# A change to a kernel

A Trainium2 kernel in raw Bass. Each change is traced through the code before it is run; then its result is given, and at the end why.

## The inputs

From the reference program:

~~~python
kernel_name = 'mk_sandwich_d1_jaxref_r4_8ac30d'
~~~

The reference program's inputs, by name, type and shape:

~~~text
L0_attn_x: float32 [4, 512, 512]
L0_attn_Wq: float32 [16, 32, 32]
L0_attn_Wdkv: float32 [16, 128, 32]
L0_attn_Wuk: float32 [16, 128, 32]
L0_attn_Wuv: float32 [16, 128, 32]
L0_attn_ln_g: float32 [16, 128]
L0_attn_ln_b: float32 [16, 128]
L0_attn_Wo_h: float32 [16, 32, 32]
L0_attn_Wo: float32 [512, 512]
L0_attn_bo: float32 [512]
L0_ffn_w_gate: int8 [512, 2048]
L0_ffn_w_up: int8 [512, 2048]
L0_ffn_w_down: int8 [2048, 512]
L0_ffn_s_gate: float32 [2048]
L0_ffn_s_up: float32 [2048]
L0_ffn_s_down: float32 [512]
~~~

## The kernel

This version passes the check below. Parts that the changes do not touch are left out, as marked.

~~~python
import math
from contextlib import ExitStack
import concourse.bass as bass
from concourse import mybir
P = 128
BATCH, SEQ, EMB = 4, 512, 512
HEADS, HD, LAT = 16, 32, 128
INTER = 2048
TOKENS = BATCH * SEQ
TILES = TOKENS // P
SEQ_TILES = SEQ // P
UNITS = BATCH * HEADS
GROUPS = EMB // P
GH = P // HD
ITILES = INTER // P
CHUNK = 512
CTILES = CHUNK // P
STACK = 3 * HD
EPS = 1e-5
VH = HD + 1
VW = 2 * VH
X2_SCALE = 2048.0
KEY_BOUND = 256.0
VALUE_BOUND = 2048.0
LATENT_MAX = 11.5
FUSE_BOUND = 32000.0
RAW_BOUND = 2.0 ** 16
NEG = -1e30
SETUP_PE = ["mean", "wukT", "wuvT", "vecT", "bdqT", "bdoT", "A", "U", "G", "M", "N", "keybound", "keybias",
            "vb", "valuebound", "woT0", "woT1", "woT2", "woT3", "fuseT", "fuseall", "bo"]
SETUP_DVE = ["ones", "bdzero", "gmnzero", "Wc", "wukT", "vecT", "bdqT", "gA", "bA", "absA", "gU", "bU",
             "absU", "bounds", "G", "M", "N", "keybias", "vb", "fusemax", "fusered", "fusescale", "bo", "done"]
SETUP_ACT = ["wuvT", "bdoT", "woT0", "woT1", "woT2", "woT3"]
def nth(order, name):
    return order.index(name) + 1
class Step:
    def __init__(self, unit, loop, const):
        self.unit, self.loop, self.const = unit, loop, const
    def minus(self, lag):
        return Step(self.unit, self.loop, self.const - lag)
    def times(self, k, plus=0):
        whole = k * self.const + plus
        return whole if self.loop is None else self.loop * (k * self.unit) + whole
    @property
    def parity(self):
        return self.const % 2
    @property
    def batch(self):
        q = self.const // self.unit
        return q if self.loop is None else self.loop + q
    @property
    def sub(self):
        return self.const % self.unit
def wait(eng, sem, value):
    if isinstance(value, int) and value <= 0:
        return
    eng.wait_ge(sem, value)
def wait_apart(eng, sem, value, tally):
    if isinstance(value, int) and value <= 0:
        return
    eng.wait_ge(sem, value)
    eng.sem_inc(tally, 1)
def pipelined(eng, n, unit, stages, peel=4):
    deepest = max(lag for lag, _ in stages)
    def step(s, base):
        for lag, fn in stages:
            at = s.minus(lag)
            if base is None or 0 <= base - lag < n:
                fn(at)
    for s in range(peel):
        step(Step(unit, None, s), s)
    with eng.Fori(peel // unit, n // unit) as loop:
        for u in range(unit):
            step(Step(unit, loop, u), None)
    for s in range(n, n + deepest):
        step(Step(unit, None, s), s)
def block_kernel(nc, x, Wq, Wdkv, Wuk, Wuv, ln_g, ln_b, Wo_h, Wo, bo, w_gate, w_up, w_down,
                 s_gate, s_up, s_down, out):
    f32, f16, bf16 = mybir.dt.float32, mybir.dt.float16, mybir.dt.bfloat16
    ALU, ACT, AX = mybir.AluOpType, mybir.ActivationFunctionType, mybir.AxisListType
    ctx = ExitStack()
    with ctx:
        def sb(name, shape, dt):
            return ctx.enter_context(nc.sbuf_tensor(name, shape, dt))
        def sem(name):
            return ctx.enter_context(nc.semaphore(name))
# ... lines 87 to 97 left out
        small = sb("small", [P, 2, 96], f32)
        negmax = sb("negmax", [P, 2, SEQ_TILES, HD], f16)
        rowmax = sb("rowmax", [P, 2, SEQ_TILES], f32)
        rsum = sb("rsum", [P, SEQ_TILES], f32)
        scratch = sb("scratch", [P, 64], f32)
        GMN = sb("GMN", [P, GROUPS, 3, P], f32)
# ... lines 104 to 107 left out
        TMP = sb("TMP", [P, 10 * EMB], f32)
        Q = sb("Q", [P, UNITS * SEQ_TILES * STACK], f16)
        K = sb("K", [P, UNITS * SEQ_TILES * STACK], f16)
        V = sb("V", [P, UNITS * SEQ_TILES * VW], f16)
        O = sb("O", [P, UNITS * SEQ_TILES * HD], f32)
        qst = Q[:, :].rearrange("p (n s c) -> p n s c", s=SEQ_TILES, c=STACK)
        kst = K[:, :].rearrange("p (n s c) -> p n s c", s=SEQ_TILES, c=STACK)
        vst = V[:, :].rearrange("p (n s c) -> p n s c", s=SEQ_TILES, c=VW)
        ost = O[:, :].rearrange("p (n s c) -> p n s c", s=SEQ_TILES, c=HD)
        def carve(t, start, shape, dt=f32):
            n = math.prod(shape)
            words = n if dt == f32 else n // 2
            v = t[:, start:start + words] if t.dtype == f32 else t[:, 2 * start:2 * (start + words)].bitcast(f32)
            v = v if dt == f32 else v.bitcast(dt)
            names = "abcd"[:len(shape)]
            return v.rearrange(f"p ({' '.join(names)}) -> p {' '.join(names)}",
                               **{k: s for k, s in zip(names[1:], shape[1:])}) if len(shape) > 1 else v
        wdkv_sb = carve(O, 0, [EMB])
# ... lines 126 to 137 left out
        gA, bA, absA, gU, bU, absU = (carve(V, EMB * n, [EMB]) for n in range(6))
        p_x = carve(TMP, 0, [2, EMB])
        p_ln = carve(TMP, 1024, [2, EMB])
        p_xT = carve(TMP, 2048, [2, GROUPS, P])
        p_prod = carve(TMP, 3072, [GROUPS, P])
        p_key = carve(TMP, 3584, [2, EMB])
        p_value = carve(TMP, 4608, [EMB])
        gmn_flat = GMN[:, :, :, :].rearrange("p g m c -> p (g m c)")
        prob = carve(TMP, 0, [2, 1280])
        prob_parts = carve(TMP, 2560, [2, 2, 1280], f16)
        qk = gmn_flat[:, 0:1024].bitcast(f16).rearrange("p (b a t) -> p b a t", b=2, a=2)
        causal = gmn_flat[:, 1024:1024 + SEQ]
        o_x = carve(TMP, 0, [2, EMB])
        o_in = carve(TMP, 1024, [2, EMB])
        o_T = carve(TMP, 2048, [2, GROUPS, P])
        o_y = carve(TMP, 3072, [2, EMB])
        o_x2 = gmn_flat[:, 0:EMB]
        o_parts = gmn_flat[:, EMB:3 * EMB].bitcast(f16).rearrange("p (b h c) -> p b h c", b=2, h=2)
        w_gu = V[:, 0:2 * GROUPS * INTER].rearrange("p (m k n) -> p m k n", m=2, k=GROUPS)
        x2T = K[:, 0:2 * GROUPS * TOKENS].rearrange("p (h k t) -> p (h k) t", h=2, k=GROUPS)
        fused = Q[:, 0:2 * ITILES * CHUNK].rearrange("p (h i t) -> p h i t", h=2, i=ITILES)
        w_dn = Q[:, 2 * ITILES * CHUNK:3 * ITILES * CHUNK].rearrange("p (i n) -> p i n", i=ITILES)
        f_silu = carve(TMP, 0, [2, CHUNK])
        f_prod = carve(TMP, 1024, [2, CHUNK])
        f_y = carve(TMP, 2048, [2, EMB])
        f_out = WoT[:, :, :]
        SCORE_AT = [(2, 384), (3, 0), (2, 0), (1, 0)]
        SHIFTED_AT = [(4, 0), (5, 0), (6, 0), (5, 384)]
        PROB_AT = [0, 512, 1024, 896]
        PS = ctx.enter_context(nc.psum_tensor("PS", [P, 8, 512], f32))
        def bank(n):
            return PS[:, n, :]
        def bank16(n):
            return PS[:, n, :].bitcast(f16)
        def by_head(ap):
            return ap.rearrange("p (h c) -> p h c", c=HD)
        tally = sem("tally")
        consts_ready = sem("consts_ready")
        wdkv_in = sem("wdkv_in")
        heads_in = sem("heads_in")
        vecs_in = sem("vecs_in")
        blockdiag_in = sem("blockdiag_in")
        wo_in = sem("wo_in")
        rows_in = sem("rows_in")
        setup_pe = sem("setup_pe")
        setup_dve = sem("setup_dve")
        setup_act = sem("setup_act")
        setup_chain = sem("setup_chain")
        p_x_in = [sem("p_x_in_even"), sem("p_x_in_odd")]
        p_stats_chain = sem("p_stats_chain")
        p_stats = sem("p_stats")
        p_pool_chain = sem("p_pool_chain")
        p_rstd = sem("p_rstd")
        p_ln_ready = sem("p_ln_ready")
        p_hi_ready = sem("p_hi_ready")
        p_lo_ready = sem("p_lo_ready")
        p_T_done = sem("p_T_done")
        p_xT_ready = sem("p_xT_ready")
        p_G_done = sem("p_G_done")
        p_MN_done = sem("p_MN_done")
        p_prod_ready = sem("p_prod_ready")
        p_var_done = sem("p_var_done")
        p_var_eps = sem("p_var_eps")
        p_root_ready = sem("p_root_ready")
        p_newton_chain = sem("p_newton_chain")
        p_key_raw = sem("p_key_raw")
        p_key_ready = sem("p_key_ready")
        p_khi_ready = sem("p_khi_ready")
        p_klo_ready = sem("p_klo_ready")
        p_value_ready = sem("p_value_ready")
        p_vhi_ready = sem("p_vhi_ready")
        p_vlo_ready = sem("p_vlo_ready")
        projected = sem("projected")
        att_consts = sem("att_consts")
        key_rows = sem("key_rows")
        att_mask = sem("att_mask")
        stack_T = sem("stack_T")
        stack_ready = sem("stack_ready")
        scores_done = sem("scores_done")
        max_done = sem("max_done")
        negmax_chain = sem("negmax_chain")
        negmax_ready = sem("negmax_ready")
        negmax_T = sem("negmax_T")
        negmax_stacked = sem("negmax_stacked")
        shifted_done = sem("shifted_done")
        prob_ready = sem("prob_ready")
        prob_hi_ready = sem("prob_hi_ready")
        prob_lo_ready = sem("prob_lo_ready")
        pv_done = sem("pv_done")
        rsum_ready = sem("rsum_ready")
        o_stored = sem("o_stored")
        attended = sem("attended")
        o_x_in = [sem("o_x_in_even"), sem("o_x_in_odd")]
        o_staged = sem("o_staged")
        o_T_done = sem("o_T_done")
        o_T_ready = sem("o_T_ready")
        o_proj_done = sem("o_proj_done")
        o_y_chain = sem("o_y_chain")
        o_y_stats = sem("o_y_stats")
        o_y_pool = sem("o_y_pool")
        o_y_rstd = sem("o_y_rstd")
        o_y_ln = sem("o_y_ln")
        o_x1_chain = sem("o_x1_chain")
        o_x1_stats = sem("o_x1_stats")
        o_x1_pool = sem("o_x1_pool")
        o_x1_rstd = sem("o_x1_rstd")
        o_x2_ready = sem("o_x2_ready")
        o_hi_ready = sem("o_hi_ready")
        o_lo_ready = sem("o_lo_ready")
        o_x2T_done = sem("o_x2T_done")
        o_x2T_ready = sem("o_x2T_ready")
        wffn_in = sem("wffn_in")
# ... lines 250 to 266 left out
        PRIMED = 2
# ... lines 268 to 270 left out
        def heads_of(t, stack, lo, hi):
            return stack[:, bass.ds(t.batch * HEADS, HEADS), t.sub, lo:hi]
        def arrived(eng, sems, t):
            eng.wait_ge(sems[t.parity], half(t))
        def half(t):
            whole = 16 * (t.const // 2 + 1)
            return whole if t.loop is None else t.loop * (8 * t.unit) + whole
        def across(r):
            return r.unsqueeze(2).to_broadcast([P, HEADS, HD])
        block = ctx.enter_context(nc.Block())
        @block.sync
        def _(sp):
# ... lines 283 to 289 left out
            for a in range(GH):
                for dst, w in ((bdq, Wq), (bdo, Wo_h)):
                    sp.dma_start(dst[HD * a:HD * a + HD, :, HD * a:HD * a + HD],
                                 w.rearrange("(g a) i j -> a i g j", a=GH)[a]).then_inc(blockdiag_in, 16)
            sp.dma_start(wo_nat, Wo.rearrange("(m p) n -> p m n", p=P)).then_inc(wo_in, 16)
            sp.dma_start(bo_all[:, :], bo.partition_broadcast(P)).then_inc(rows_in, 16)
            sp.dma_start(sdown[:, :], s_down.partition_broadcast(P)).then_inc(rows_in, 16)
            def load_x(dst, sems, used, t):
                wait(sp, used, t.times(1, -1))
                sp.dma_start(dst[:, t.parity, :], x_tiles[:, bass.ds(t.times(1), 1), :]
                             .rearrange("p a e -> p (a e)")).then_inc(sems[t.parity], 16)
            pipelined(sp, TILES, 4, [(0, lambda t: load_x(p_x, p_x_in, p_ln_ready, t))])
            sp.wait_ge(attended, 4)
            pipelined(sp, TILES, 4, [(0, lambda t: load_x(o_x, o_x_in, o_x1_stats, t))])
            sp.sem_inc(chunk_stored, 1)
            with sp.Fori(0, BATCH) as c:
# ... lines 306 to 313 left out
        def _(pool):
# ... lines 315 to 335 left out
            def x_scale(t):
                rstd(small[:, t.parity, :], p_stats, p_ln_ready, p_pool_chain, p_rstd, t)
            def x_low(t):
                pool.wait_ge(p_hi_ready, t.times(1, 1))
                pool.tensor_tensor(heads_of(t, qst, HD, 2 * HD), by_head(p_ln[:, t.parity, :]),
                                   heads_of(t, qst, 0, HD), ALU.subtract).then_inc(p_lo_ready, 1)
            def key_bias(t):
                pool.wait_ge(p_key_raw, t.times(1, 1))
                pool.tensor_tensor(p_key[:, t.parity, :], p_key[:, t.parity, :], keybias[:, :], ALU.add)\
                    .then_inc(p_key_ready, 1)
            pool.wait_ge(consts_ready, 9)
            def value_low(t):
                pool.wait_ge(p_vhi_ready, t.times(1, 1))
                pool.tensor_tensor(heads_of(t, vst, VH, VH + HD), by_head(p_value), heads_of(t, vst, 0, HD),
                                   ALU.subtract).then_inc(p_vlo_ready, 1)
            pipelined(pool, TILES, 4, [(0, x_scale), (0, x_low), (2, key_bias), (2, value_low)])
            pool.wait_ge(p_vlo_ready, TILES)
            pool.sem_inc(projected, 1)
            pool.wait_ge(projected, 4)
            pool.memset(causal, 0.0).then_inc(att_consts, 1)
            pool.wait_ge(att_consts, 1)
            pool.affine_select(out=causal[:, SEQ - P:], in_=causal[:, SEQ - P:], compare_op=ALU.is_ge, fill=NEG,
                               base=0, pattern=[[-1, P]], channel_multiplier=1).then_inc(att_mask, 1)
            def prob_low(h):
                pool.wait_ge(prob_hi_ready, h.times(1, 1))
                pool.tensor_tensor(prob_parts[:, h.parity, 1, :], prob[:, h.parity, :],
                                   prob_parts[:, h.parity, 0, :], ALU.subtract).then_inc(prob_lo_ready, 1)
            pipelined(pool, UNITS, 2, [(0, prob_low)], peel=6)
            pool.wait_ge(prob_lo_ready, UNITS)
            pool.sem_inc(attended, 1)
            pool.wait_ge(attended, 4)
# ... lines 367 to 369 left out
            def y_scale(t):
                rstd(small[:, t.parity, :], o_y_stats, o_y_ln, o_y_pool, o_y_rstd, t)
            def x1_scale(t):
                rstd(small[:, t.parity, 32:], o_x1_stats, o_x2_ready, o_x1_pool, o_x1_rstd, t, gain=X2_SCALE)
            def x2_low(t):
                pool.wait_ge(o_hi_ready, t.times(1, 1))
                pool.tensor_tensor(o_parts[:, t.parity, 1, :], o_x2, o_parts[:, t.parity, 0, :], ALU.subtract)\
                    .then_inc(o_lo_ready, 1)
            pipelined(pool, TILES, 4, [(2, x1_scale), (1, y_scale), (2, x2_low)])
            pool.wait_ge(o_lo_ready, TILES)
            pool.sem_inc(mixed, 1)
# ... lines 381 to 403 left out
        def _(act):
            for name, n, dst in (("wuvT", 2, wuvT), ("bdoT", 4, bdoT)):
                act.wait_ge(setup_pe, nth(SETUP_PE, name))
                act.activation(dst.rearrange("p g c -> p (g c)"), bank(n), ACT.Copy).then_inc(setup_act, 1)
            act.wait_ge(setup_dve, nth(SETUP_DVE, "bounds"))
            for k in range(GROUPS):
                act.wait_ge(setup_pe, nth(SETUP_PE, f"woT{k}"))
                act.activation(WoT[:, k, :], bank(6 + k % 2), ACT.Copy, scale=kscale[:, 3:4]).then_inc(setup_act, 1)
            def ln(t):
                st = small[:, t.parity, :]
                act.wait_ge(p_rstd, t.times(1, 1))
                wait(act, p_lo_ready, t.times(1, -1))
                wait(act, p_T_done, t.times(1, -1))
                act.activation(p_ln[:, t.parity, :], p_x[:, t.parity, :], ACT.Identity,
                               scale=st[:, 9:10], bias=st[:, 10:11]).then_inc(p_ln_ready, 1)
                act.wait_ge(p_ln_ready, t.times(1, 1))
                act.activation(heads_of(t, qst, 0, HD), by_head(p_ln[:, t.parity, :]), ACT.Copy)\
                    .then_inc(p_hi_ready, 1)
            def xT(t):
                act.wait_ge(p_T_done, t.times(1, 1))
                wait(act, p_prod_ready, t.times(1, -1))
                wait(act, p_MN_done, t.times(1, -1))
                act.activation(p_xT[:, t.parity, :, :].rearrange("p g c -> p (g c)"), bank(0), ACT.Copy)\
                    .then_inc(p_xT_ready, 1)
            def root(t):
                st = small[:, t.parity, 16:]
                act.wait_ge(p_var_eps, t.times(1, 1))
                act.activation(st[:, 16:32], st[:, 0:16], ACT.Sqrt).then_inc(p_root_ready, 1)
            def key_high(t):
                act.wait_ge(p_key_ready, t.times(1, 1))
                act.activation(heads_of(t, kst, 0, HD), by_head(p_key[:, t.parity, :]), ACT.Copy)\
                    .then_inc(p_khi_ready, 1)
            def value_high(t):
                act.wait_ge(p_value_ready, t.times(1, 1))
                act.activation(heads_of(t, vst, 0, HD), by_head(p_value), ACT.Copy).then_inc(p_vhi_ready, 1)
            pipelined(act, TILES, 4, [(0, ln), (0, xT), (1, root), (2, key_high), (2, value_high)])
            act.wait_ge(p_khi_ready, TILES)
            act.wait_ge(p_vhi_ready, TILES)
            act.wait_ge(p_xT_ready, TILES)
            act.sem_inc(projected, 1)
            def exps(h):
                act.wait_ge(shifted_done, h.times(1, 1))
                wait(act, prob_lo_ready, h.times(1, -1))
                act.activation(prob[:, h.parity, 0:1024], PS[:, 4:6, :].rearrange("p a t -> p (a t)"), ACT.Exp,
                               scale=kscale[:, 2:3])
                act.activation(prob[:, h.parity, 1024:1280], PS[:, 6, 0:256], ACT.Exp,
                               scale=kscale[:, 2:3]).then_inc(prob_ready, 1)
                act.wait_ge(prob_ready, h.times(1, 1))
                wait(act, pv_done, h.times(1, -1))
                act.activation(prob_parts[:, h.parity, 0, :], prob[:, h.parity, :], ACT.Copy)\
                    .then_inc(prob_hi_ready, 1)
            act.wait_ge(projected, 4)
            pipelined(act, UNITS, 2, [(0, exps)], peel=6)
            act.wait_ge(prob_hi_ready, UNITS)
            act.sem_inc(attended, 1)
            def stage_o(t):
                wait(act, o_T_done, t.times(1, -1))
                act.activation(by_head(o_in[:, t.parity, :]), heads_of(t, ost, 0, HD), ACT.Copy)\
                    .then_inc(o_staged, 1)
            def oT(t):
                act.wait_ge(o_T_done, t.times(1, 1))
                wait(act, o_proj_done, t.times(1, -1))
                act.activation(o_T[:, t.parity, :, :].rearrange("p g c -> p (g c)"), bank(0), ACT.Copy)\
                    .then_inc(o_T_ready, 1)
            def y_norm(t):
                st = small[:, t.parity, :]
                act.wait_ge(o_y_rstd, t.times(1, 1))
                act.activation(o_y[:, t.parity, :], o_y[:, t.parity, :], ACT.Identity,
                               scale=st[:, 9:10], bias=st[:, 10:11]).then_inc(o_y_ln, 1)
            def x2_high(t):
                act.wait_ge(o_x2_ready, t.times(1, 1))
                wait(act, o_x2T_done, t.times(1, -1))
                act.activation(o_parts[:, t.parity, 0, :], o_x2, ACT.Copy).then_inc(o_hi_ready, 1)
            def x2_T(t):
                act.wait_ge(o_x2T_done, t.times(1, 1))
                act.activation(x2T[:, :, bass.ds(t.times(P), P)],
                               bank16(3).rearrange("p (k c) -> p k c", c=P), ACT.Copy).then_inc(o_x2T_ready, 1)
            act.wait_ge(attended, 4)
            pipelined(act, TILES, 4, [(0, stage_o), (0, oT), (1, y_norm), (2, x2_high), (3, x2_T)])
            act.wait_ge(o_x2T_ready, TILES)
            act.sem_inc(mixed, 1)
            act.wait_ge(mixed, 4)
            for primed in (silu_ready, fhi_ready, y_ln):
                act.sem_inc(primed, PRIMED)
            with act.Fori(0, BATCH) as c:
                act.wait_ge(down_done, c * CTILES + 1)
                with act.Fori(0, ITILES // 2) as j:
                    for u in range(2):
# ... lines 492 to 497 left out
                        act.activation(fused[:, 0, bass.ds(i, 1), :].rearrange("p a t -> p (a t)"),
                                       f_prod[:, u, :], ACT.Copy).then_inc(fhi_ready, 1)
                for u in range(CTILES):
                    st = small[:, u % 2, :]
# ... lines 502 to 505 left out
        def _(dve):
            links = [0]
            def link(ins):
                links[0] += 1
                ins.then_inc(setup_chain, 1)
                dve.wait_ge(setup_chain, links[0])
            def absolute(out, a):
                return dve.scalar_tensor_tensor(out, a, -1.0, a, ALU.mult, ALU.max)
            dve.memset(ones[:, :], 1.0).then_inc(setup_dve, 1)
            dve.memset(bdq, 0.0)
# ... lines 516 to 519 left out
            for a in range(GH):
                dve.memset(headsum[HD * a:HD * a + HD, a:a + 1], 1.0)
            dve.wait_ge(wdkv_in, 16)
            dve.wait_ge(setup_pe, nth(SETUP_PE, "mean"))
            dve.scalar_tensor_tensor(wc, bank(0), -1.0 / LAT, wdkv_sb, ALU.mult, ALU.add).then_inc(setup_dve, 1)
            for name, n, dst in (("wukT", 1, wukT.rearrange("p g c -> p (g c)")), ("vecT", 5, vec[:, :]),
                                 ("bdqT", 3, bdqT.rearrange("p g c -> p (g c)"))):
                dve.wait_ge(setup_pe, nth(SETUP_PE, name))
                dve.tensor_copy(dst, PS[:, n, 0:dst.shape[1]]).then_inc(setup_dve, 1)
            dve.wait_ge(setup_dve, nth(SETUP_DVE, "vecT"))
            g, b = vec[:, 0:HEADS], vec[:, HEADS:2 * HEADS]
# ... lines 531 to 543 left out
            absolute(absU, absU).then_inc(setup_dve, 1)
            for n, name, at, most in ((6, "keybound", 0, KEY_BOUND), (7, "valuebound", 3, VALUE_BOUND)):
                dve.wait_ge(setup_pe, nth(SETUP_PE, name))
                link(dve.tensor_reduce(kscale[:, at:at + 1], bank(n), AX.X, ALU.max))
                link(dve.tensor_scalar(kscale[:, at:at + 1], kscale[:, at:at + 1], 1e-30, 1.0 / most,
                                       ALU.max, ALU.mult))
            link(dve.reciprocal(kscale[:, 1:2], kscale[:, 0:1]))
            link(dve.tensor_scalar(kscale[:, 2:3], kscale[:, 0:1], 1.0 / math.sqrt(LAT), None, ALU.mult))
            dve.reciprocal(kscale[:, 4:5], kscale[:, 3:4]).then_inc(setup_dve, 1)
            dve.wait_ge(setup_dve, nth(SETUP_DVE, "bounds"))
            for m, name in enumerate(("G", "M", "N")):
                dve.wait_ge(setup_pe, nth(SETUP_PE, name))
                for a in range(GH):
                    rows = slice(HD * a, HD * a + HD)
                    src = bank(m).rearrange("p (g c) -> p g c", c=P)[rows, :, rows]
                    last = dve.tensor_scalar(GMN[rows, :, m, rows], src,
# ... lines 560 to 572 left out
            link(dve.tensor_scalar(scratch[:, 18:19], bank(3)[:, 0:1], 1e-30, RAW_BOUND ** 2 / FUSE_BOUND,
                                   ALU.max, ALU.mult))
            link(dve.reciprocal(scratch[:, 19:20], scratch[:, 18:19]))
            dve.tensor_scalar(sgate[:, :], vec[:, 32:48], 1.0 / X2_SCALE, None, ALU.mult)
            dve.tensor_scalar(sup[:, :], vec[:, 48:64], scratch[:, 19:20], 1.0 / X2_SCALE, ALU.mult, ALU.mult)
# ... lines 578 to 580 left out
            dve.tensor_tensor(bo_all[:, :], bank(5), bo_all[:, :], ALU.add).then_inc(setup_dve, 1)
            dve.memset(vst[:, :, :, HD:VH], 1.0)
            dve.memset(vst[:, :, :, VW - 1:VW], 0.0).then_inc(setup_dve, 1)
            def x_stats(t):
                st = small[:, t.parity, :]
                arrived(dve, p_x_in, t)
                wait(dve, p_rstd, t.times(1, -1))
                dve.bn_stats(st[:, 0:6], p_x[:, t.parity, :]).then_inc(p_stats_chain, 1)
                wait_apart(dve, p_stats_chain, t.times(1, 1), tally)
                dve.bn_aggr(st[:, 6:8], st[:, 0:6]).then_inc(p_stats, 1)
            def product(t):
                dve.wait_ge(p_G_done, t.times(1, 1))
                wait(dve, p_var_done, t.times(1, 0))
                dve.tensor_tensor(p_prod.rearrange("p g c -> p (g c)"), bank(1),
                                  p_xT[:, t.parity, :, :].rearrange("p g c -> p (g c)"), ALU.mult)\
                    .then_inc(p_prod_ready, 1)
            def newton(t):
                st = small[:, t.parity, 16:]
                a, y, s = st[:, 0:16], st[:, 32:48], st[:, 48:64]
                dve.wait_ge(p_root_ready, t.times(1, 1))
                dve.reciprocal(y, st[:, 16:32]).then_inc(p_newton_chain, 1)
                dve.wait_ge(p_newton_chain, t.times(5, 1))
                dve.tensor_tensor(s, y, y, ALU.mult).then_inc(p_newton_chain, 1)
# ... lines 604 to 609 left out
            def key_raw(t):
                dve.wait_ge(p_newton_chain, t.times(5, 5))
                dve.wait_ge(p_MN_done, t.times(1, 1))
                wait(dve, p_klo_ready, t.times(1, -1))
                dve.tensor_tensor(by_head(p_key[:, t.parity, :]), by_head(bank(4 + t.parity)),
                                  across(small[:, t.parity, 48:64]), ALU.mult).then_inc(p_key_raw, 1)
            def var_eps(t):
                dve.wait_ge(p_var_done, t.times(1, 1))
                dve.tensor_scalar(small[:, t.parity, 16:32], bank(3)[:, 0:HEADS], 0.0, EPS, ALU.max, ALU.add)\
                    .then_inc(p_var_eps, 1)
            def value(t):
                wait(dve, p_vlo_ready, t.times(1, 0))
                dve.tensor_tensor(by_head(p_value), by_head(bank(6 + t.parity)),
                                  across(small[:, t.parity, 48:64]), ALU.mult).then_inc(p_value_ready, 1)
            def parts(t):
                dve.wait_ge(p_hi_ready, t.times(1, 1))
                dve.tensor_copy(heads_of(t, qst, 2 * HD, STACK), heads_of(t, qst, 0, HD))
                dve.wait_ge(p_khi_ready, t.times(1, 1))
                dve.tensor_copy(heads_of(t, kst, HD, 2 * HD), heads_of(t, kst, 0, HD))
                dve.tensor_tensor(heads_of(t, kst, 2 * HD, STACK), by_head(p_key[:, t.parity, :]),
                                  heads_of(t, kst, 0, HD), ALU.subtract).then_inc(p_klo_ready, 1)
            pipelined(dve, TILES, 4, [(0, x_stats), (1, product), (2, newton), (2, key_raw), (1, var_eps),
                                      (2, value), (3, parts)])
            dve.wait_ge(p_klo_ready, TILES)
            dve.sem_inc(projected, 1)
            dve.wait_ge(projected, 4)
            dve.memset(qk[STACK:P, :, 1, :], 0.0).then_inc(key_rows, 1)
            dve.wait_ge(key_rows, 1)
            dve.memset(qk[STACK:STACK + 2, :, 1, :], 1.0).then_inc(key_rows, 1)
            dve.wait_ge(att_mask, 1)
            def maxima(h):
                wait_apart(dve, scores_done, h.times(1, 1), tally)
                for s, (n, at) in enumerate(SCORE_AT):
                    width = (s + 1) * P
                    last = dve.tensor_tensor_reduce(
                        out=PS[:, n, at:at + width], in0=PS[:, n, at:at + width], in1=causal[:, SEQ - width:],
                        scale=1.0, scalar=NEG, op0=ALU.add, op1=ALU.max,
                        accum_out=rowmax[:, h.parity, s:s + 1])
                last.then_inc(max_done, 1)
                dve.wait_ge(max_done, h.times(1, 1))
                wait(dve, negmax_T, h.times(1, -1))
                dve.tensor_scalar(negmax[:, h.parity, :, 0], rowmax[:, h.parity, :], -1.0, None, ALU.mult)\
                    .then_inc(negmax_chain, 1)
                dve.wait_ge(negmax_chain, h.times(1, 1))
                dve.scalar_tensor_tensor(negmax[:, h.parity, :, 1], rowmax[:, h.parity, :], -1.0,
                                         negmax[:, h.parity, :, 0], ALU.mult, ALU.subtract)\
                    .then_inc(negmax_ready, 1)
            def stacks(h):
                dve.wait_ge(stack_T, h.times(1, 1))
                wait(dve, shifted_done, h.times(1, -1))
                dve.tensor_copy(qk[0:STACK, h.parity, :, :].rearrange("p a t -> p (a t)"),
                                bank16(0)[0:STACK, :]).then_inc(stack_ready, 1)
            def negmax_rows(h):
                dve.wait_ge(negmax_T, h.times(1, 1))
                wait(dve, shifted_done, h.times(1, -1))
                dve.tensor_copy(qk[STACK:P, h.parity, 0, :], bank16(0)[STACK:P, 0:SEQ])\
                    .then_inc(negmax_stacked, 1)
            def normalise(h):
                dve.wait_ge(pv_done, h.times(1, 1))
                pv = PS[:, 7, 0:SEQ_TILES * VH].rearrange("p (s c) -> p s c", c=VH)
                dve.reciprocal(rsum[:, :], pv[:, :, HD]).then_inc(rsum_ready, 1)
                dve.wait_ge(rsum_ready, h.times(1, 1))
                dve.tensor_tensor(ost[:, bass.ds(h.times(1), 1), :, :].rearrange("p a s c -> p (a s) c"),
                                  pv[:, :, 0:HD],
                                  rsum[:, :].unsqueeze(2).to_broadcast([P, SEQ_TILES, HD]), ALU.mult)\
                    .then_inc(o_stored, 1)
            pipelined(dve, UNITS, 2, [(1, maxima), (0, stacks), (4, normalise), (1, negmax_rows)], peel=6)
            dve.wait_ge(o_stored, UNITS)
            dve.sem_inc(attended, 1)
            def x1(t):
                st = small[:, t.parity, 32:]
                arrived(dve, o_x_in, t)
                dve.wait_ge(o_y_ln, t.times(1, 1))
                wait(dve, o_x1_rstd, t.times(1, -1))
                dve.tensor_tensor(heads_of(t, ost, 0, HD), by_head(o_y[:, t.parity, :]),
                                  by_head(o_x[:, t.parity, :]), ALU.add).then_inc(o_x1_chain, 1)
                wait_apart(dve, o_x1_chain, t.times(2, 1), tally)
                dve.bn_stats(st[:, 0:6], heads_of(t, ost, 0, HD)).then_inc(o_x1_chain, 1)
                wait_apart(dve, o_x1_chain, t.times(2, 2), tally)
                dve.bn_aggr(st[:, 6:8], st[:, 0:6]).then_inc(o_x1_stats, 1)
            def y(t):
                st = small[:, t.parity, :]
                dve.wait_ge(o_proj_done, t.times(1, 1))
                wait(dve, o_y_rstd, t.times(1, -1))
                dve.tensor_tensor(o_y[:, t.parity, :], bank(1 + t.parity), bo_all[:, :], ALU.add)\
                    .then_inc(o_y_chain, 1)
                dve.wait_ge(o_y_chain, t.times(2, 1))
                dve.bn_stats(st[:, 0:6], o_y[:, t.parity, :]).then_inc(o_y_chain, 1)
                wait_apart(dve, o_y_chain, t.times(2, 2), tally)
                dve.bn_aggr(st[:, 6:8], st[:, 0:6]).then_inc(o_y_stats, 1)
            def x2(t):
                st = small[:, t.parity, 32:]
                dve.wait_ge(o_x1_rstd, t.times(1, 1))
                wait(dve, o_lo_ready, t.times(1, 0))
                dve.tensor_scalar(by_head(o_x2), heads_of(t, ost, 0, HD), st[:, 9:10], st[:, 10:11],
                                  ALU.mult, ALU.add).then_inc(o_x2_ready, 1)
            dve.wait_ge(attended, 4)
            pipelined(dve, TILES, 4, [(2, x1), (1, y), (2, x2)])
            dve.wait_ge(o_x2_ready, TILES)
            dve.sem_inc(mixed, 1)
            dve.wait_ge(mixed, 4)
# ... lines 711 to 723 left out
                def add_residual(u):
                    t = c * CTILES + u
                    dve.wait_ge(y_ln, t + (1 + PRIMED))
                    dve.tensor_tensor(by_head(f_out[:, u, :]), by_head(f_y[:, u % 2, :]),
                                      ost[:, bass.ds(c * HEADS, HEADS), u, :], ALU.add).then_inc(out_ready, 1)
# ... lines 729 to 744 left out
        def _(pe):
            def transposes(n, src, ident_, name):
                for g in range(GROUPS):
                    last = pe.transpose(PS[:, n, P * g:P * g + P], src(g), ident_)
                last.then_inc(setup_pe, 1)
            def products(n, lhs, rhs, name):
                for g in range(GROUPS):
                    last = pe.matmul(PS[:, n, P * g:P * g + P], lhs(g), rhs(g), start=True, stop=True)
                last.then_inc(setup_pe, 1)
            def tile_of(m):
                return lambda g: m[:, P * g:P * g + P]
            def group_of(m):
                return lambda g: m[:, g, :]
            pe.wait_ge(setup_dve, nth(SETUP_DVE, "ones"))
            pe.wait_ge(wdkv_in, 16)
# ... lines 760 to 764 left out
            pe.wait_ge(vecs_in, 64)
            pe.transpose(PS[:, 5, 0:64], vec_rows[0:64, :], ident[0:64, 0:64]).then_inc(setup_pe, 1)
            pe.wait_ge(blockdiag_in, 128)
            transposes(3, group_of(bdq), ident[:, :], "bdqT")
# ... lines 769 to 800 left out
            def keys_values(t):
                wait(pe, p_value_ready, t.times(1, -1))
                for m, n in ((1, 4), (2, 6)):
                    for g in range(GROUPS):
                        last = pe.matmul(PS[:, n + t.parity, P * g:P * g + P], p_xT[:, t.parity, g, :],
                                         GMN[:, g, m, :], start=True, stop=True)
                last.then_inc(p_MN_done, 1)
            def variance(t):
                pe.wait_ge(p_prod_ready, t.times(1, 1))
                wait(pe, p_var_eps, t.times(1, 0))
                for g in range(GROUPS):
                    last = pe.matmul(bank(3)[:, GH * g:GH * g + GH], p_prod[:, g, :], headsum[:, :],
                                     start=True, stop=True)
                last.then_inc(p_var_done, 1)
            def xln_T(t):
                pe.wait_ge(p_ln_ready, t.times(1, 1))
                wait(pe, p_xT_ready, t.times(1, 0))
                for g in range(GROUPS):
                    last = pe.transpose(PS[:, 0, P * g:P * g + P], p_ln[:, t.parity, P * g:P * g + P],
                                        ident[:, :])
                last.then_inc(p_T_done, 1)
            def gram(t):
                pe.wait_ge(p_xT_ready, t.times(1, 1))
                wait(pe, p_prod_ready, t.times(1, 0))
                for g in range(GROUPS):
                    last = pe.matmul(PS[:, 1, P * g:P * g + P], GMN[:, g, 0, :], p_xT[:, t.parity, g, :],
                                     start=True, stop=True)
                last.then_inc(p_G_done, 1)
            pe.wait_ge(setup_dve, nth(SETUP_DVE, "done"))
            pipelined(pe, TILES, 4, [(1, keys_values), (1, variance), (0, xln_T), (0, gram)])
            pe.wait_ge(p_MN_done, TILES)
            pe.wait_ge(p_var_done, TILES)
            pe.sem_inc(projected, 1)
            def scores(h):
                pe.wait_ge(stack_ready, h.times(1, 1))
                wait(pe, max_done, h.times(1, 0))
                for s, (n, at) in enumerate(SCORE_AT):
                    last = pe.matmul(PS[:, n, at:at + (s + 1) * P], qk[0:STACK, h.parity, 0, P * s:P * s + P],
                                     qk[0:STACK, h.parity, 1, 0:(s + 1) * P], start=True, stop=True)
                last.then_inc(scores_done, 1)
            def shifted(h):
                pe.wait_ge(negmax_stacked, h.times(1, 1))
                wait(pe, prob_ready, h.times(1, 0))
                for t, (n, at) in enumerate(SHIFTED_AT):
                    pe.matmul(PS[:, n, at:at + SEQ - P * t], qk[:, h.parity, 1, P * t:P * t + P],
                              qk[:, h.parity, 0, P * t:SEQ], start=True, stop=False)
                    last = pe.matmul(PS[:, n, at:at + P], identb[:, :], causalT[:, :], start=False, stop=True)
                last.then_inc(shifted_done, 1)
            def weighted(h):
                pe.wait_ge(prob_lo_ready, h.times(1, 1))
                wait(pe, o_stored, h.times(1, 0))
                for s in range(SEQ_TILES):
                    for t in range(s + 1):
                        at = PROB_AT[t] + P * (s - t)
                        v = vst[:, bass.ds(h.times(1), 1), t, :].rearrange("p a c -> p (a c)")
                        for n, (part, lo) in enumerate(((0, 0), (0, VH), (1, 0))):
                            last = pe.matmul(PS[:, 7, VH * s:VH * s + VH],
                                             prob_parts[:, h.parity, part, at:at + P], v[:, lo:lo + VH],
                                             start=(t == 0 and n == 0), stop=(t == s and n == 2))
                last.then_inc(pv_done, 1)
            def stack_transposes(h):
                wait(pe, stack_ready, h.times(1, 0))
                for a, stack in enumerate((qst, kst)):
                    for s in range(SEQ_TILES):
                        last = pe.transpose(bank16(0)[0:STACK, SEQ * a + P * s:SEQ * a + P * s + P],
                                            stack[:, bass.ds(h.times(1), 1), s, :].rearrange("p a c -> p (a c)"),
                                            ident16[:, :])
                last.then_inc(stack_T, 1)
            def negmax_transposes(h):
                pe.wait_ge(negmax_ready, h.times(1, 1))
                wait(pe, negmax_stacked, h.times(1, 0))
                for s in range(SEQ_TILES):
                    last = pe.transpose(bank16(0)[STACK:P, P * s:P * s + P], negmax[:, h.parity, s, :],
                                        ident16[:, :])
                last.then_inc(negmax_T, 1)
            pe.wait_ge(projected, 4)
            pe.wait_ge(key_rows, 2)
            pipelined(pe, UNITS, 2, [(4, weighted), (1, scores), (2, shifted), (0, stack_transposes),
                                     (1, negmax_transposes)], peel=6)
            pe.wait_ge(pv_done, UNITS)
            pe.sem_inc(attended, 1)
            def project(t):
                pe.wait_ge(o_T_ready, t.times(1, 1))
                wait(pe, o_y_stats, t.times(1, -1))
                for g in range(GROUPS):
                    last = pe.matmul(bank(1 + t.parity), o_T[:, t.parity, g, :], WoT[:, g, :],
                                     start=(g == 0), stop=(g == GROUPS - 1))
                last.then_inc(o_proj_done, 1)
            def o_transposes(t):
                pe.wait_ge(o_staged, t.times(1, 1))
                wait(pe, o_T_ready, t.times(1, 0))
                for g in range(GROUPS):
                    last = pe.transpose(PS[:, 0, P * g:P * g + P], o_in[:, t.parity, P * g:P * g + P],
                                        ident[:, :])
                last.then_inc(o_T_done, 1)
            def x2_transposes(t):
                pe.wait_ge(o_lo_ready, t.times(1, 1))
                wait(pe, o_x2T_ready, t.times(1, 0))
                for part in range(2):
                    for k in range(GROUPS):
                        at = P * (part * GROUPS + k)
                        last = pe.transpose(bank16(3)[:, at:at + P], o_parts[:, t.parity, part, P * k:P * k + P],
                                            ident16[:, :])
                last.then_inc(o_x2T_done, 1)
            pe.wait_ge(attended, 4)
            pipelined(pe, TILES, 4, [(1, project), (0, o_transposes), (3, x2_transposes)])
            pe.wait_ge(o_x2T_done, TILES)
            pe.sem_inc(mixed, 1)
            pe.wait_ge(mixed, 4)
            pe.wait_ge(wffn_in, 48)
            pe.sem_inc(down_done, 1)
            with pe.Fori(0, BATCH) as c:
                with pe.Fori(0, ITILES // 2) as j:
# ... lines 914 to 935 left out
_INS = ["L0_attn_x", "L0_attn_Wq", "L0_attn_Wdkv", "L0_attn_Wuk", "L0_attn_Wuv", "L0_attn_ln_g", "L0_attn_ln_b",
        "L0_attn_Wo_h", "L0_attn_Wo", "L0_attn_bo", "L0_ffn_w_gate", "L0_ffn_w_up", "L0_ffn_w_down",
        "L0_ffn_s_gate", "L0_ffn_s_up", "L0_ffn_s_down"]
def kernel(**inputs):
# ... lines 940 to 944 left out
    for name in _INS:
# ... lines 946 to 949 left out
        args.append(nc.dram_tensor(f"in_{name}", a.shape, mybir.dt.from_np(a.dtype), kind="ExternalInput").ap())
    args.append(nc.dram_tensor("out_x", (BATCH, SEQ, EMB), mybir.dt.float32, kind="ExternalOutput").ap())
    block_kernel(nc, *args)
    r = run_bass_kernel_spmd(nc, [arrays], core_ids=[0])
    return r.results[0]["out_x"]
~~~

## The check

Each version is built for the chip and then run in the instruction-level simulator with its race detector on. The run must end, and the outputs must be finite and agree with the reference within bounds. A version can fail by a data race, a semaphore race, a deadlock, NaN or inf, wrong values, a read of memory that it has not written, or a refusal by the build. The simulator fills memory that was never written with NaN and refuses most reads of bytes that still belong to an earlier tile.

## Change 1, to the kernel above

~~~diff
--- before.py
+++ after.py
@@ -169,6 +169,9 @@
             return PS[:, n, :]
         def bank16(n):
             return PS[:, n, :].bitcast(f16)
+        def pv_of(h):
+            at = 256 * h.parity
+            return PS[:, 7, at:at + SEQ_TILES * VH].rearrange("p (s c) -> p s c", c=VH)
         def by_head(ap):
             return ap.rearrange("p (h c) -> p h c", c=HD)
         tally = sem("tally")
@@ -212,7 +215,8 @@
         key_rows = sem("key_rows")
         att_mask = sem("att_mask")
         stack_T = sem("stack_T")
-        stack_ready = sem("stack_ready")
+        query_ready = sem("query_ready")
+        key_ready = sem("key_ready")
         scores_done = sem("scores_done")
         max_done = sem("max_done")
         negmax_chain = sem("negmax_chain")
@@ -452,8 +456,13 @@
                 wait(act, pv_done, h.times(1, -1))
                 act.activation(prob_parts[:, h.parity, 0, :], prob[:, h.parity, :], ACT.Copy)\
                     .then_inc(prob_hi_ready, 1)
+            def queries(h):
+                act.wait_ge(stack_T, h.times(1, 1))
+                wait(act, shifted_done, h.times(1, -1))
+                act.activation(qk[0:STACK, h.parity, 0, :], bank16(0)[0:STACK, 0:SEQ], ACT.Copy)\
+                    .then_inc(query_ready, 1)
             act.wait_ge(projected, 4)
-            pipelined(act, UNITS, 2, [(0, exps)], peel=6)
+            pipelined(act, UNITS, 2, [(0, queries), (2, exps)], peel=6)
             act.wait_ge(prob_hi_ready, UNITS)
             act.sem_inc(attended, 1)
             def stage_o(t):
@@ -654,11 +663,11 @@
                 dve.scalar_tensor_tensor(negmax[:, h.parity, :, 1], rowmax[:, h.parity, :], -1.0,
                                          negmax[:, h.parity, :, 0], ALU.mult, ALU.subtract)\
                     .then_inc(negmax_ready, 1)
-            def stacks(h):
+            def keys(h):
                 dve.wait_ge(stack_T, h.times(1, 1))
                 wait(dve, shifted_done, h.times(1, -1))
-                dve.tensor_copy(qk[0:STACK, h.parity, :, :].rearrange("p a t -> p (a t)"),
-                                bank16(0)[0:STACK, :]).then_inc(stack_ready, 1)
+                dve.tensor_copy(qk[0:STACK, h.parity, 1, :], bank16(0)[0:STACK, SEQ:])\
+                    .then_inc(key_ready, 1)
             def negmax_rows(h):
                 dve.wait_ge(negmax_T, h.times(1, 1))
                 wait(dve, shifted_done, h.times(1, -1))
@@ -666,14 +675,14 @@
                     .then_inc(negmax_stacked, 1)
             def normalise(h):
                 dve.wait_ge(pv_done, h.times(1, 1))
-                pv = PS[:, 7, 0:SEQ_TILES * VH].rearrange("p (s c) -> p s c", c=VH)
+                pv = pv_of(h)
                 dve.reciprocal(rsum[:, :], pv[:, :, HD]).then_inc(rsum_ready, 1)
                 dve.wait_ge(rsum_ready, h.times(1, 1))
                 dve.tensor_tensor(ost[:, bass.ds(h.times(1), 1), :, :].rearrange("p a s c -> p (a s) c"),
                                   pv[:, :, 0:HD],
                                   rsum[:, :].unsqueeze(2).to_broadcast([P, SEQ_TILES, HD]), ALU.mult)\
                     .then_inc(o_stored, 1)
-            pipelined(dve, UNITS, 2, [(1, maxima), (0, stacks), (4, normalise), (1, negmax_rows)], peel=6)
+            pipelined(dve, UNITS, 2, [(1, maxima), (0, keys), (5, normalise), (1, negmax_rows)], peel=6)
             dve.wait_ge(o_stored, UNITS)
             dve.sem_inc(attended, 1)
             def x1(t):
@@ -832,7 +841,8 @@
             pe.wait_ge(p_var_done, TILES)
             pe.sem_inc(projected, 1)
             def scores(h):
-                pe.wait_ge(stack_ready, h.times(1, 1))
+                pe.wait_ge(query_ready, h.times(1, 1))
+                pe.wait_ge(key_ready, h.times(1, 1))
                 wait(pe, max_done, h.times(1, 0))
                 for s, (n, at) in enumerate(SCORE_AT):
                     last = pe.matmul(PS[:, n, at:at + (s + 1) * P], qk[0:STACK, h.parity, 0, P * s:P * s + P],
@@ -848,18 +858,19 @@
                 last.then_inc(shifted_done, 1)
             def weighted(h):
                 pe.wait_ge(prob_lo_ready, h.times(1, 1))
-                wait(pe, o_stored, h.times(1, 0))
+                wait(pe, o_stored, h.times(1, -1))
                 for s in range(SEQ_TILES):
                     for t in range(s + 1):
                         at = PROB_AT[t] + P * (s - t)
                         v = vst[:, bass.ds(h.times(1), 1), t, :].rearrange("p a c -> p (a c)")
                         for n, (part, lo) in enumerate(((0, 0), (0, VH), (1, 0))):
-                            last = pe.matmul(PS[:, 7, VH * s:VH * s + VH],
+                            last = pe.matmul(pv_of(h)[:, s, :],
                                              prob_parts[:, h.parity, part, at:at + P], v[:, lo:lo + VH],
                                              start=(t == 0 and n == 0), stop=(t == s and n == 2))
                 last.then_inc(pv_done, 1)
             def stack_transposes(h):
-                wait(pe, stack_ready, h.times(1, 0))
+                wait(pe, query_ready, h.times(1, 0))
+                wait(pe, key_ready, h.times(1, 0))
                 for a, stack in enumerate((qst, kst)):
                     for s in range(SEQ_TILES):
                         last = pe.transpose(bank16(0)[0:STACK, SEQ * a + P * s:SEQ * a + P * s + P],
@@ -875,7 +886,7 @@
                 last.then_inc(negmax_T, 1)
             pe.wait_ge(projected, 4)
             pe.wait_ge(key_rows, 2)
-            pipelined(pe, UNITS, 2, [(4, weighted), (1, scores), (2, shifted), (0, stack_transposes),
+            pipelined(pe, UNITS, 2, [(1, scores), (2, shifted), (0, stack_transposes), (4, weighted),
                                      (1, negmax_transposes)], peel=6)
             pe.wait_ge(pv_done, UNITS)
             pe.sem_inc(attended, 1)
~~~

### Trace

1. The hunks in diff order.
 - `pv_of(h)`: new view of bank 7, fp32 columns 0:132 for even h and 256:388 for odd h.
 - `stack_ready` becomes `query_ready` and `key_ready`.
 - ACT gains `queries`: bank 0, f16 columns 0:512, partitions 0:96, into `qk[0:96, parity, 0, :]`. `exps` moves from lag 0 to lag 2.
 - DVE `stacks` becomes `keys`: bank 0, f16 columns 512:1024, into `qk[0:96, parity, 1, :]`.
 - `normalise` reads `pv_of(h)` and moves from lag 4 to lag 5.
 - PE `scores` waits on both new semaphores.
 - PE `weighted` writes `pv_of(h)` and relaxes its `o_stored` wait from h to h-1.
 - `stack_transposes` waits on both new semaphores.
 - In the PE stage list `weighted` moves behind `stack_transposes`.

2. Shapes. 4 * 33 = 132 fp32 columns, and 256 + 132 = 388 <= 512, so both halves fit in one 2 KiB bank. `bank16(0)` has 1024 f16 columns, so `SEQ:` gives 512 for the keys, matching `qk`. ACT may read f16 from PSUM at element alignment and writes f16 to SBUF. The operands are legal, and every byte of `qk[0:96]` still has a writer.

3. Do the new waits close a cycle? Step s on each engine:
 - PE: scores(s-1), shifted(s-2), stackT(s), weighted(s-4), negmaxT(s-1).
 - DVE: maxima(s-1), keys(s), normalise(s-5), negmax_rows(s-1).
 - ACT: queries(s), exps(s-2).

 Step 0: stackT(0) has no positive wait, then queries(0) and keys(0) run. Step 1: scores(0) needs both semaphores at 1, which is met. Step 6: scores(5) needs `max_done` 5 from maxima(4) in DVE step 5; shifted(4) needs `prob_ready` 4 from exps(3) in ACT step 5; stackT(6) needs query and key counts of 6 from step 5; weighted(2) needs `prob_lo_ready` 3 and `o_stored` 1, from normalise(0) in DVE step 5. queries(6) needs `shifted_done` 5, which PE step 6 raises before stackT(6). The second half of exps(4) needs `pv_done` 3 from weighted(2), which does not need exps(4). All of it advances. The deepest lag 5 is below `peel=6`, and the drain to s = 68 runs normalise(63) at 68. No hang.

4. Is `qk` overwritten while in use? queries(h) and keys(h) wait for `shifted_done` >= h-1, so shifted(h-2), the last reader of that parity, has finished; scores(h-2) precedes it on PE, where matmuls complete in order. negmax_rows writes partitions 96:128, disjoint bytes. shifted(h) follows scores(h) on PE, which waited for both copies. The bytes are ordered.

5. Is bank 0 overwritten early? stackT(h) waits for `query_ready` >= h and `key_ready` >= h, so both readers of h-1 are done. negmaxT writes partitions 96:128, another quadrant from the readers of 0:96. PE against the readers is closed.

6. Are the two readers of bank 0 ordered with each other? ACT has `act.wait_ge(stack_T, h.times(1, 1))` and DVE has `dve.wait_ge(stack_T, h.times(1, 1))`, each followed by `shifted_done` >= h-1. For h = 6 both pass at `stack_T` 7 and `shifted_done` 5. Neither `query_ready` nor `key_ready` is waited on by the other reader. ACT reads bytes 0:1024 and DVE bytes 1024:2048 of the same bank, partitions 0:96, three shared quadrants. The Trainium skill's PSUM page says that two engines on one bank and quadrant at once collide, disjoint columns and two reads included. The former code had a single DVE copy here. At h = 0 both are released by the same increment, with DVE and ACT otherwise waiting. This is an unordered bank conflict, from the first head on.

7. Does bank 7 stay exclusive? The old wait `o_stored` >= h made weighted(h) follow normalise(h-1). Now `wait(pe, o_stored, h.times(1, -1))` gives only normalise(h-2). Take h = 1: its value is 0, so no wait is issued. weighted(0) ends and raises `pv_done` to 1; normalise(0) may then read columns 0:132 in DVE step 5. PE in step 5 runs stackT(5), then weighted(1), writing columns 256:388 once `prob_lo_ready` reaches 2. normalise(0) stands behind keys(5), which waits for stackT(5), the block just ahead of weighted(1).

8. Does any other wait order weighted(h) after normalise(h-1)? At h = 20, s = 24: weighted(20) needs `o_stored` 19, and normalise(19) raises 20. stackT(24) needs `key_ready` 24 from keys(23), DVE step 23, before normalise(19) in step 24. `prob_lo_ready` 21 comes from exps(20), which needs `pv_done` 19 and `shifted_done` 21, neither a product of normalise(19). In the other direction normalise(19) needs `pv_done` 20, weighted(19) only. So PE writes and DVE reads bank 7 on all four quadrants, with neither before the other. Distinct bytes do not help, since the conflict is per bank and quadrant. At h = 63 the same holds with `o_stored` 62.

9. Could the `start=True` of weighted(h+1), which clears the whole bank's bits, spoil weighted(h)? All matmuls of h are complete before it in PE order, and their data stays; only bits are cleared. Values in the halves are not harmed by accumulation state.

10. Semaphore counts: `query_ready` has only ACT increments and `key_ready` only DVE increments, one per head, 64 in all. Each has one producer in order, so no wait can be met by a different increment. `prob` and `prob_parts` keep their waits `prob_lo_ready` >= h-1 and `pv_done` >= h-1, so the lag change does not loosen them.

11. Weighing: progress, `qk` bytes, counts and values hold. Two bank conflicts stand: ACT against DVE reads on bank 0, met first at head 0, and PE writes against DVE reads on bank 7, met from head 1 with the relaxed `o_stored` wait. The second is a write against a read, the plainest form. The forecast is a data race by PSUM bank conflict; the remaining doubt is whether the detector compares banks or only bytes.

Verdict before the run: it fails with a data race (chance of passing: 15 in 100).

### Result

The version failed with a data race.

~~~text
PsumBankConflict: PSUM bank conflict (core 0): Activation READ(PS) and the earlier DVE READ(PS) both use PSUM bank 0, partitions 0-31, and nothing orders them: the earlier instruction is DVE instruction #285 and engine Activation is only synchronized with DVE instructions through #284.
Prior Instruction I-2002 : DVE TensorCopy wait:S[stack_T]>=1 out=[dt.float16@GMN_set+512:[[3072, 96], [1, 512]]] in=[dt.float16@PS_set+512:[[8192, 96], [1, 512]]]  update:S[key_ready]++1
Current Instruction I-1139 : ACT Activation wait:S[stack_T]>=1 out=[dt.float16@GMN_set:[[3072, 96], [1, 512]]] in=[dt.float16@PS_set:[[8192, 96], [1, 512]], 0, 1, 0] func=ActivationFunctionType.Copy  update:S[query_ready]++1
~~~

## Why change 1 failed

Another version passed the same check. Against the failing version (the hunks that bear on the fault; 3 others are left out):

~~~diff
--- before.py
+++ after.py
@@ -456,13 +453,8 @@
                 wait(act, pv_done, h.times(1, -1))
                 act.activation(prob_parts[:, h.parity, 0, :], prob[:, h.parity, :], ACT.Copy)\
                     .then_inc(prob_hi_ready, 1)
-            def queries(h):
-                act.wait_ge(stack_T, h.times(1, 1))
-                wait(act, shifted_done, h.times(1, -1))
-                act.activation(qk[0:STACK, h.parity, 0, :], bank16(0)[0:STACK, 0:SEQ], ACT.Copy)\
-                    .then_inc(query_ready, 1)
             act.wait_ge(projected, 4)
-            pipelined(act, UNITS, 2, [(0, queries), (2, exps)], peel=6)
+            pipelined(act, UNITS, 2, [(0, exps)], peel=6)
             act.wait_ge(prob_hi_ready, UNITS)
             act.sem_inc(attended, 1)
             def stage_o(t):
@@ -655,34 +647,37 @@
                         scale=1.0, scalar=NEG, op0=ALU.add, op1=ALU.max,
                         accum_out=rowmax[:, h.parity, s:s + 1])
                 last.then_inc(max_done, 1)
+            def negmax_high(h):
                 dve.wait_ge(max_done, h.times(1, 1))
                 wait(dve, negmax_T, h.times(1, -1))
                 dve.tensor_scalar(negmax[:, h.parity, :, 0], rowmax[:, h.parity, :], -1.0, None, ALU.mult)\
                     .then_inc(negmax_chain, 1)
+            def negmax_low(h):
                 dve.wait_ge(negmax_chain, h.times(1, 1))
                 dve.scalar_tensor_tensor(negmax[:, h.parity, :, 1], rowmax[:, h.parity, :], -1.0,
                                          negmax[:, h.parity, :, 0], ALU.mult, ALU.subtract)\
                     .then_inc(negmax_ready, 1)
-            def keys(h):
+            def stacks(h):
                 dve.wait_ge(stack_T, h.times(1, 1))
                 wait(dve, shifted_done, h.times(1, -1))
-                dve.tensor_copy(qk[0:STACK, h.parity, 1, :], bank16(0)[0:STACK, SEQ:])\
-                    .then_inc(key_ready, 1)
+                dve.tensor_copy(qk[0:STACK, h.parity, :, :].rearrange("p a t -> p (a t)"),
+                                bank16(0)[0:STACK, :]).then_inc(stack_ready, 1)
             def negmax_rows(h):
                 dve.wait_ge(negmax_T, h.times(1, 1))
                 wait(dve, shifted_done, h.times(1, -1))
                 dve.tensor_copy(qk[STACK:P, h.parity, 0, :], bank16(0)[STACK:P, 0:SEQ])\
                     .then_inc(negmax_stacked, 1)
+            def sum_inverse(h):
+                dve.wait_ge(pv_done, h.times(1, 1))
+                wait(dve, o_stored, h.times(1, 0))
+                dve.reciprocal(rsum[:, :], pv[:, :, HD]).then_inc(rsum_ready, 1)
             def normalise(h):
-                dve.wait_ge(pv_done, h.times(1, 1))
-                pv = pv_of(h)
-                dve.reciprocal(rsum[:, :], pv[:, :, HD]).then_inc(rsum_ready, 1)
                 dve.wait_ge(rsum_ready, h.times(1, 1))
                 dve.tensor_tensor(ost[:, bass.ds(h.times(1), 1), :, :].rearrange("p a s c -> p (a s) c"),
                                   pv[:, :, 0:HD],
                                   rsum[:, :].unsqueeze(2).to_broadcast([P, SEQ_TILES, HD]), ALU.mult)\
                     .then_inc(o_stored, 1)
-            pipelined(dve, UNITS, 2, [(1, maxima), (0, keys), (5, normalise), (1, negmax_rows)], peel=6)
+            pipelined(dve, UNITS, 2, [(1, maxima), (0, stacks), (1, negmax_high), (4, sum_inverse), (1, negmax_low), (4, normalise), (1, negmax_rows)], peel=6)
             dve.wait_ge(o_stored, UNITS)
             dve.sem_inc(attended, 1)
             def x1(t):
@@ -841,8 +836,7 @@
             pe.wait_ge(p_var_done, TILES)
             pe.sem_inc(projected, 1)
             def scores(h):
-                pe.wait_ge(query_ready, h.times(1, 1))
-                pe.wait_ge(key_ready, h.times(1, 1))
+                pe.wait_ge(stack_ready, h.times(1, 1))
                 wait(pe, max_done, h.times(1, 0))
                 for s, (n, at) in enumerate(SCORE_AT):
                     last = pe.matmul(PS[:, n, at:at + (s + 1) * P], qk[0:STACK, h.parity, 0, P * s:P * s + P],
@@ -858,19 +852,18 @@
                 last.then_inc(shifted_done, 1)
             def weighted(h):
                 pe.wait_ge(prob_lo_ready, h.times(1, 1))
-                wait(pe, o_stored, h.times(1, -1))
+                wait(pe, o_stored, h.times(1, 0))
                 for s in range(SEQ_TILES):
                     for t in range(s + 1):
                         at = PROB_AT[t] + P * (s - t)
                         v = vst[:, bass.ds(h.times(1), 1), t, :].rearrange("p a c -> p (a c)")
                         for n, (part, lo) in enumerate(((0, 0), (0, VH), (1, 0))):
-                            last = pe.matmul(pv_of(h)[:, s, :],
+                            last = pe.matmul(pv[:, s, :],
                                              prob_parts[:, h.parity, part, at:at + P], v[:, lo:lo + VH],
                                              start=(t == 0 and n == 0), stop=(t == s and n == 2))
                 last.then_inc(pv_done, 1)
             def stack_transposes(h):
-                wait(pe, query_ready, h.times(1, 0))
-                wait(pe, key_ready, h.times(1, 0))
+                wait(pe, stack_ready, h.times(1, 0))
                 for a, stack in enumerate((qst, kst)):
                     for s in range(SEQ_TILES):
                         last = pe.transpose(bank16(0)[0:STACK, SEQ * a + P * s:SEQ * a + P * s + P],
~~~

The message names head 0. `act.wait_ge(stack_T, h.times(1, 1))` in `queries` and `dve.wait_ge(stack_T, h.times(1, 1))` in `keys` both become true at `stack_T` 1. The `shifted_done` waits have value -1 there, so none is issued. ACT then reads `bank16(0)[0:STACK, 0:SEQ]` while DVE reads `bank16(0)[0:STACK, SEQ:]`. These are disjoint halves of bank 0 on the same partitions 0 to 95, and neither engine waits on the other's `query_ready` or `key_ready`. The message says this directly: Activation is synchronized with DVE only through #284, and the DVE copy is #285. Later heads have the same gap, since `shifted_done` orders both readers only after earlier heads.

The deciding rule is in the Trainium skill's PSUM page and in the message: two engines on one bank and 32-partition quadrant must be ordered, reads against reads and disjoint columns included.

The repair drops `queries` and restores `stacks`, one DVE copy of the whole bank followed by one `stack_ready` increment. With a single reading engine the pair no longer exists, so this is a cure.

A chip would be harmed too when the reads overlap: the page gives `PSUM_COLLISION`, status 1004 and mostly wrong data for colliding readers. This kernel was not run on a chip.

The trace in hindsight. The forecast was right. Step 6 decided it: same bank, three shared quadrants, release by one increment and no wait between the readers, already at head 0. The result settles the doubt in step 11: the checker compares banks, not only bytes, and applies this to two reads.

Steps 7 and 8 name a second fault, PE writing one half of bank 7 while DVE reads the other. The message does not name that pair, so it is likely but not run. The passing version does not have it: `wait(pe, o_stored, h.times(1, 0))` again puts `weighted(h)` after `normalise(h-1)`. The verdict did not rest on left-out lines.

To carry over. When one PSUM evacuation is split between ScalarE and VectorE, or one bank is halved for double buffering, check that a wait orders every pair of engines on that bank and quadrant. Disjoint columns, or both accesses being reads, do not remove the conflict.
